# A change to a kernel

A Trainium2 kernel in raw Bass. Each change is traced through the code before it is run; then its result is given, and at the end why.

## The inputs

From the reference program:

~~~python
kernel_name = 'mk_gnn_resnorm_d1_gnn_r8_fce729'
_drawn_inputs = setup_inputs
def setup_inputs(seed: int=0):
    np.random.seed(seed)
    _w = jnp.asarray
    def _rec_inputs():
        import jax
        import jax.numpy as jnp
        _gk = jax.random.key(seed)
        x = -8.776e-05 + 1 * jax.random.normal(jax.random.fold_in(_gk, 1), (6250, 512), jnp.float32)
        _s = jax.random.randint(jax.random.fold_in(_gk, 2), (50000,), 0, 6250, jnp.int32)
        _d = jax.random.randint(jax.random.fold_in(_gk, 3), (50000,), 0, 6250, jnp.int32)
        _loop = jnp.arange(6250, dtype=jnp.int32)
        src = jnp.concatenate([_s, _d, _loop])
        dst = jnp.concatenate([_d, _s, _loop])
        _o = jnp.argsort(dst, stable=True)
        src = src[_o]
        dst = dst[_o]
        return (x, src, dst)
    x, src, dst = _rec_inputs()
    def _L0_gnn_setup():
        import jax, jax.numpy as jnp
        import numpy as np
        N_NODES = 1250
        N_EDGES = 20000
        D_IN = 512
        D_HID = 512
        D_OUT = 512
        def _gcn_norm(edge_index, n_nodes):
            loop = jnp.arange(n_nodes, dtype=edge_index.dtype)
            src = jnp.concatenate([edge_index[0], loop])
            dst = jnp.concatenate([edge_index[1], loop])
            deg = jax.ops.segment_sum(jnp.ones_like(dst, dtype=jnp.float32), dst, num_segments=n_nodes)
            dinv = jnp.where(deg > 0, jax.lax.rsqrt(jnp.maximum(deg, 1.0)), 0.0)
            norm = dinv[src] * dinv[dst]
            return (src, dst, norm)
        def _gcn_conv(x, W, b, src, dst, norm, n_nodes):
            xw = x @ W
            msg = xw[src] * norm[:, None]
            out = jax.ops.segment_sum(msg, dst, num_segments=n_nodes)
            return out + b
        key = jax.random.key(seed)
        ks = jax.random.split(key, 8)
        x = jax.random.normal(ks[0], (N_NODES, D_IN), dtype=jnp.float32)
        edge_index = jax.random.randint(ks[1], (2, N_EDGES), 0, N_NODES, dtype=jnp.int64)
        def glorot(k, fan_in, fan_out):
            s = jnp.sqrt(6.0 / (fan_in + fan_out))
            return jax.random.uniform(k, (fan_in, fan_out), dtype=jnp.float32, minval=-s, maxval=s)
        W1 = glorot(ks[2], D_IN, D_HID)
        W2 = glorot(ks[3], D_HID, D_OUT)
        W3 = glorot(ks[4], D_OUT, D_OUT)
        b1 = jnp.zeros((D_HID,), jnp.float32)
        b2 = jnp.zeros((D_OUT,), jnp.float32)
        b3 = jnp.zeros((D_OUT,), jnp.float32)
        return {'x': x, 'edge_index': edge_index, 'W1': W1, 'b1': b1, 'W2': W2, 'b2': b2, 'W3': W3, 'b3': b3}
    _L0_gnn_all = _L0_gnn_setup()
    _L0_gnn_in = {k: v for k, v in _L0_gnn_all.items() if k in ('W1', 'b1', 'W2', 'b2', 'W3', 'b3')}
    del _L0_gnn_all
    return {'x': x, 'src': src, 'dst': dst, 'L0_gnn_W1': _L0_gnn_in['W1'], 'L0_gnn_b1': _L0_gnn_in['b1'], 'L0_gnn_W2': _L0_gnn_in['W2'], 'L0_gnn_b2': _L0_gnn_in['b2'], 'L0_gnn_W3': _L0_gnn_in['W3'], 'L0_gnn_b3': _L0_gnn_in['b3']}
def setup_inputs(seed=0):
    import zlib
    import numpy as np
    out = dict(_drawn_inputs(seed))
    spreads = {'L0_gnn_b1': (0.0, 0.1), 'L0_gnn_b2': (0.0, 0.1), 'L0_gnn_b3': (0.0, 0.1)}
    factors = {}
    for name, (base, spread) in spreads.items():
        noise = np.random.default_rng([zlib.crc32(name.encode()), seed]).standard_normal(out[name].shape)
        drawn = base * np.exp(spread * noise) if base else spread * noise
        out[name] = jnp.asarray(drawn.astype(out[name].dtype))
    for name, factor in factors.items():
        out[name] = (out[name] * factor).astype(out[name].dtype)
    return out
~~~

## The kernel

This version passes the check below. Parts that the changes do not touch are left out, as marked.

~~~python
from contextlib import ExitStack
import concourse.bass as bass
from concourse import mybir
F32 = mybir.dt.float32
I32 = mybir.dt.int32
F32R = mybir.dt.float32r
BF16 = mybir.dt.bfloat16
U8 = mybir.dt.uint8
ALU = mybir.AluOpType
ACT = mybir.ActivationFunctionType
AX = mybir.AxisListType
P = 128
EPS = 1e-5
LAYERS = 3
# ... lines 15 to 19 left out
CPG = CPW * CPQ
RING_QUADS = 5
STORE_QUADS = 7
DENSE = 17
# ... lines 24 to 31 left out
BLOCK = 4
# ... lines 33 to 45 left out
def gcn_three_layers_resnorm(nc, x, src, dst, W1, b1, W2, b2, W3, b3, out):
    N, D = x.shape
# ... lines 48 to 50 left out
    LAST = N - (TILES - 1) * P
    LIST_STEPS = -(-E // (P * CPS))
# ... lines 53 to 58 left out
    TAIL_ROWS = FULL_ROWS - FULL_BLOCKS * P
    TAIL_EDGES = E - FULL_ROWS * P
    X_BATCH = 4
    LAST_WHOLE = LAST - LAST % 16
    LAST_PARTS = [(0, LAST_WHOLE), (LAST_WHOLE, LAST - LAST_WHOLE)]
# ... lines 64 to 69 stand in the diff
    CPB = GPB * LPG
    MIDS = 2 * P // LOW
    EDGES = E - N
    USED = -(-EDGES // P)
    GROUPS = -(-USED // CPG)
# ... lines 75 to 77 left out
    DENSE_GROUPS, EARLY_GROUPS = dense_groups(DENSE), dense_groups(EARLY_DENSE)
# ... lines 79 to 84 left out
    GROUP = [(layer, own) for layer in range(LAYERS) for own in range(FIRST[layer], GROUPS)]
# ... lines 86 to 88 left out
    GROUP_AT = [sum(layer < l for layer, own in GROUP) for l in range(LAYERS + 1)]
    QUAD_AT = [sum(GROUP[g][0] < l for g, a in QUAD) for l in range(LAYERS + 1)]
    QUADS_TO = [sum(h <= g for h, a in QUAD) for g in range(ALL_GROUPS)]
    LAYER_QUADS = [QUAD_AT[l + 1] - QUAD_AT[l] for l in range(LAYERS)]
    DENSE_QUADS = LAYER_QUADS[1]
    BLOCKS = (TILES - 1) // BLOCK + 1
    UNITS = BLOCKS * DENSE
    WINDOWS = DENSE * P // WINDOW
# ... lines 97 to 111 left out
    UNITS_TO = [0, DENSE_QUADS - 6, DENSE_QUADS - 24]
    LAST_TO = DENSE_QUADS - 3
    RING = STORE_QUADS * CPQ
    LOOP_TILES = TILES - 2
# ... lines 116 to 121 left out
    def unit_quads(layer):
        last = DENSE if layer == LAYERS - 1 else 0
        inner = UNITS - DENSE - last
        return ([-1] * DENSE + [UNITS_FROM + (UNITS_TO[layer] - UNITS_FROM) * k // inner for k in range(inner)]
                + [UNITS_TO[layer] + (LAST_TO - UNITS_TO[layer]) * k // DENSE for k in range(last)])
    UNIT_QUAD = [unit_quads(layer) for layer in range(LAYERS)]
    def load_quads(quads):
        at = [-1] * (BLOCK + 1)
        for b in range(2, BLOCKS):
            free = max(0, quads[(b - 1) * DENSE - 1] + 1)
            at += [free + (quads[b * DENSE] - 3 - free) * k // BLOCK for k in range(BLOCK)]
        return at
# ... lines 134 to 152 left out
    def finish_quads(layer):
        if layer > 0:
            sparse = [(first_quad(layer, LAST_GROUP[t] + 1), 0, t) for t in range(DENSE, LOOP_TILES)]
            return sorted(sparse + [(UNIT_QUAD[layer][UNITS - DENSE + t] + 1, 1, t) for t in range(DENSE)])
        ready = sorted([(first_quad(0, LAST_GROUP[t] + 1) + 2, 0, t) for t in range(EARLY_DENSE, LOOP_TILES)]
                       + [(UNIT0_QUAD[UNITS0 - EARLY_DENSE + t] + 3, 1, t) for t in range(EARLY_DENSE)])
        found, at = [], -2
        for q, late, t in ready:
            at = max(q, at + 2)
            found.append((at, late, t))
        return sorted(found)
    FINISH = [finish_quads(layer) for layer in range(LAYERS)]
    TURN_OF = [{t: k for k, (q, late, t) in enumerate(finish)} for finish in FINISH]
    def finished_at(layer, q):
        return [t for at, late, t in FINISH[layer] if at == q]
# ... lines 168 to 198 left out
    assert all(sorted(t for q, late, t in finish) == list(range(LOOP_TILES)) for finish in FINISH)
    assert all(LAST_GROUP[t] + 1 < GROUPS for t in range(LOOP_TILES)) and window_quad(WINDOWS - 1) < LAYER_QUADS[0] - 1
    assert all(q < LAYER_QUADS[layer] for layer in range(LAYERS) for q, late, t in FINISH[layer]) and EARLY[0] >= DENSE
    assert all(abs(a[0] - b[0]) > 1 for a, b in zip(FINISH[0], FINISH[0][1:])) and len(pair_of(0)) == PAIR and Y0_SLOTS == 2 * PAIR
# ... lines 203 to 208 left out
    y_dram = [nc.dram_tensor(f"y{l}_dram", [TILES * P, D], F32, kind="Internal").ap() for l in range(LAYERS)]
    with ExitStack() as ctx:
        def sb(name, shape, dt):
            return ctx.enter_context(nc.sbuf_tensor(name, shape, dt))
        def sem(name):
            return ctx.enter_context(nc.semaphore(name))
        acc = sb("acc", [P, (TILES + 1) * D], F32)
        kept = sb("kept", [P, 2, COLS], I32)
        src_idx = kept[:, 0, :]
        lo_f = kept[:, 1, :].bitcast(F32)
        idx_stage = sb("idx_stage", [P, CPS], I32)
        mask = sb("mask", [P, 2, GROUPS], F32)
        own_slot = sb("own_slot", [P, 1], F32)
        group_tile = sb("group_tile", [1, GROUPS], I32)
        mask0 = sb("mask0", [P, 2, BOUNDARY], F32)
        first_tiles = sb("first_tiles", [1, BOUNDARY], F32)
        h_sb = sb("h_sb", [P, D], F32)
        ident = sb("ident", [P, P], F32)
        ones = sb("ones", [P, P], F32)
        place_iota = sb("place_iota", [P, P], F32)
        tile_iota = sb("tile_iota", [P, TILES], F32)
        own_place = sb("own_place", [P, 1], F32)
        own_share = sb("own_share", [P, 1], F32)
        own_next = sb("own_next", [P, 1], F32)
        own_room = sb("own_room", [P, 1], F32)
        line_at = sb("line_at", [P, LINE_BLOCKS, PAIRS], F32)
        near_at = sb("near_at", [P, SHARE // NEAR], F32)
        share = sb("share", [P, 4], F32)
        line_idx = sb("line_idx", [P, LINE_BLOCKS, PAIRS], I32)
        tile_first = sb("tile_first", [P, TILES], F32)
        broken = sb("broken", [P, 13], F32)
        unordered = sb("unordered", [1, 1], I32)
# ... lines 241 to 247 stand in the diff
            row_sb = first("row_sb", [P, D], F32)
            y0_words = first("y0_words", [P, 4, D], F32)
            onehot = first("onehot", [P, STORE_QUADS, CPQ, P], F32)
            ring = first("ring", [P, RING, D], F32)
            w2_sb = first("w2_sb", [P, FB, D], F32)
            w123 = first("w123", [P, FB, D], F32)
            bias = first("bias", [P, LAYERS, D], F32)
        y_words = 2 * D
        wide0 = sb("wide0", [P, WIDE0_SLOTS, PAIR * P], F32R)
        y0_rows = sb("y0_rows", [P, 4, D], F32R)
        sb("below_dense", [P, STORE_QUADS * CPQ * P - y_words], F32)
        dense_last = sb("dense_last", [P, y_words], F32R)
        sb("ring_rows", [P, RING_QUADS * CPQ, D], F32)
        dense_first = sb("dense_first", [P, (RING - RING_QUADS * CPQ) * D], F32R)
        x_rows = sb("x_rows", [P, D], F32R)
        wide_a = sb("wide_a", [P, WIDE_SLOTS, D], F32R)
        dense_next = sb("dense_next", [P, 3 * y_words], F32R)
        above_dense = sb("above_dense", [P, D], F32R)
        assert RING - RING_QUADS * CPQ == 2 * (YSLOTS - 4) and WIDE_SLOTS == FB - 1
# ... lines 267 to 272 stand in the diff
        any_onehot = onehot[:, 0:QUADS, :, :].rearrange("p q c n -> p (q c) n")
        tmp = ring[:, 0:CPS, :].rearrange("p c d -> p (c d)")
        cut = [0]
        def carve(words):
# ... lines 277 to 299 left out
        counts_turned = h_sb[0:LIST_GROUPS, 0:2 * P]
        tile_hot = h_sb[0:LIST_GROUPS, 2 * P:2 * P + 2 * TILES].rearrange("g (k t) -> g k t", k=2)
        tile_col = h_sb[0:LIST_GROUPS, 2 * P + 2 * TILES:2 * P + 2 * TILES + 3]
# ... lines 303 to 358 left out
        y0_raw = [y0_words[:, 1, :], y0_words[:, 3, :], w2_sb[:, 2, :], w2_sb[:, 3, :]]
        a0_slots = [src_idx[:, CHUNKS:CHUNKS + PAIR * P // 4].bitcast(U8)]
        assert CHUNKS + PAIR * P // 4 <= COLS
        free_rows = y_rows[(TILES * (LAYERS - 1) - 1 - BLOCK) % YSLOTS]
        last_x = [free_rows[:, 0, :], bias[:, 2, :]]
        last_row = [row_sb, free_rows[:, 1, :]]
# ... lines 365 to 379 left out
        count_iota = row_sb[:, 0:WIDTH]
# ... lines 381 to 396 left out
        ps = ctx.enter_context(nc.psum_tensor("ps", [P, 8, 512], F32))
        ORDER_BANK, TURN_BANK, PRODUCT_BANK, DEG_BANK = 4, 4, 5, 7
        LAST_TURN_BANKS, LAST_PRODUCT_BANK = (4, 6), 2
        LIST_BANK, OWNER_BANK, HIGH_BANK = 2, 7, 0
        X_BANK, BIAS_BANK, IOTA_BANK = 4, 5, 7
# ... lines 402 to 410 left out
        x_spread = sem("x_spread")
# ... lines 412 to 469 left out
        y_ready = sem("y_ready")
        y_stored = sem("y_stored")
        y_early = sem("y_early")
        x_loaded = sem("x_loaded")
# ... lines 474 to 479 stand in the diff
        win_masks = sem("win_masks")
        win_summed = sem("win_summed")
        win_found = sem("win_found")
        win_loaded = sem("win_loaded")
# ... lines 484 to 546 left out
        def is_static(v, value):
            return isinstance(v, int) and v == value
        def node_rows(dram, t, a, rows):
            return dram[bass.ds(P * t + a, rows), :]
        def parts_of(t):
            return LAST_PARTS if is_static(t, TILES - 1) else [(0, P)]
        def parts_done(tiles):
            return 16 * (tiles + (len(LAST_PARTS) - 1 if tiles == TILES else 0))
        def tile_of(t):
            return acc[:, bass.ds(D * t, D)]
        @block.sync
        def _(sp):
# ... lines 559 to 590 left out
            for a, rows in LAST_PARTS:
# ... lines 592 to 597 left out
            def store_last_y0():
                sp.wait_ge(y0_scaled, TILES)
                sp.dma_start(node_rows(y_dram[0], TILES - 1, 0, P), acc[:, (TILES - 1) * D:TILES * D]).then_inc(y0_stored, 16)
            def store(layer, t):
                sp.wait_ge(y_ready, layer * TILES + t + 1)
                sp.dma_start(node_rows(y_dram[layer + 1], t, 0, P), acc[:, bass.ds(D * t, D)]).then_inc(y_stored, 16)
            def load_and_finish(t):
                if not is_static(t, 0):
                    sp.wait_ge(x_spread, t)
                for a, rows in parts_of(t):
                    sp.dma_start(x_sb[a:a + rows, :], node_rows(x, t, a, rows)).then_inc(x_loaded, 16)
                sp.wait_ge(o_ready, t + 1)
                for a, rows in parts_of(t):
                    sp.dma_start(node_rows(out, t, a, rows), row_sb[a:a + rows, :]).then_inc(o_stored, 16)
            def tile_work(layer, t):
                if layer < LAYERS - 1:
# ... lines 614 to 618 left out
            def load_y0(k):
# ... lines 620 to 624 left out
                sp.dma_start(y0_raw[k % Y0_SLOTS], node_rows(y_dram[0], k, 0, P)).then_inc(y0_loaded[k % Y0_SLOTS], 16)
# ... lines 626 to 659 left out
            def load_y(layer, tile):
# ... lines 661 to 663 left out
                sp.dma_start(y_rows[n % YSLOTS][:, 1, :], node_rows(y_dram[layer], source(tile), 0, P)).then_inc(y_loaded[n % YSLOTS], 16)
            def load_last_x():
                sp.wait_ge(dense_done, units_before(LAYERS - 1, BLOCKS - 1))
                sp.wait_ge(bias_spread, LAYERS - 1)
                for k in range(2):
                    t = LOOP_TILES + k
                    for a, rows in parts_of(t):
# ... lines 671 to 686 stand in the diff
                for q in range(LAYER_QUADS[0]):
                    store_a(q)
                    load_dense0(q)
                    for t in finished_at(0, q):
                        store_rows(0, t)
# ... lines 692 to 701 left out
                    load_b3()
                sp.wait_ge(y_early, 16 * BLOCK * layer)
                for k in range(1, BLOCK + 1):
                    load_y(layer, k)
# ... lines 706 to 711 stand in the diff
                for q in range(DENSE_QUADS):
                    for k in range(BLOCK + 1, TILES):
                        if LOAD_QUAD[layer][k] == q:
                            load_y(layer, k)
                    for u in range(DENSE + ASLOTS, UNITS):
                        if UNIT_QUAD[layer][u - ASLOTS] == q:
# ... lines 718 to 724 stand in the diff
                    t = LOOP_TILES + k
                    if layer < LAYERS - 1:
                        store(layer, t)
                    else:
                        sp.wait_ge(o_ready, t + 1)
                        for a, rows in parts_of(t):
                            sp.dma_start(node_rows(out, t, a, rows), last_row[k][a:a + rows, :]).then_inc(o_stored, 16)
            with order_holds(sp):
# ... lines 733 to 739 left out
                for layer in range(LAYERS):
# ... lines 741 to 749 left out
            with sp.Else():
# ... lines 751 to 757 left out
                for layer in range(LAYERS):
                    run_tiles(sp, lambda t: tile_work(layer, t))
            sp.wait_ge(o_stored, parts_done(TILES))
        @block.gpsimd
        def _(pool):
# ... lines 763 to 774 left out
            for row, by, width, base, down in rows:
                pool.iota(row, [[by, width]], base=base, channel_multiplier=down,
# ... lines 777 to 779 left out
            for row, by, width, base, down in rows:
                pool.iota(row, [[by, width]], base=base, channel_multiplier=down,
# ... lines 782 to 792 left out
            def gather(layer, s, rows, done):
                pool.indirect_dma_start(ring[:, s, :], None, y_dram[layer],
                                        bass.IndirectOffsetOnAxis(ap=rows, axis=0)).then_inc(done, 16)
# ... lines 796 to 827 left out
            def gather_any(layer, i):
                turn = pool.to_reg(layer * LIST_STEPS + 1 + i)
                rows_stored(layer)
                pool.wait_ge(any_staged, turn)
# ... lines 832 to 854 left out
        def _(pe):
# ... lines 856 to 898 left out
            at = [0]
# ... lines 900 to 990 left out
            def turn_done_tile(t):
                turn = TURN_OF[0][t]
# ... lines 993 to 997 left out
                if turn > 0:
                    pe.wait_ge(turn_copied, turn)
                    pe.wait_ge(h_ready, turn)
# ... lines 1001 to 1093 left out
            def first_layer():
                for q in range(LAYER_QUADS[0]):
# ... lines 1096 to 1105 left out
                    for t in finished_at(0, q + 1):
                        turn_done_tile(t)
                    for t in finished_at(0, q):
                        multiply_tile(TURN_OF[0][t], TURN_BANK)
# ... lines 1110 to 1114 left out
            def last_tiles(layer):
# ... lines 1116 to 1120 left out
                pe.wait_ge(h_ready, LOOP_TILES)
                for j in range(2):
                    rows = tile_of(LOOP_TILES + j)
# ... lines 1124 to 1126 left out
                for j in range(2):
                    pe.wait_ge(turn_copied, LOOP_TILES + j + 1)
# ... lines 1129 to 1142 left out
            with order_holds(pe):
# ... lines 1144 to 1148 left out
                for layer in range(LAYERS):
# ... lines 1150 to 1154 left out
            with pe.Else():
                at[0] = FB
# ... lines 1157 to 1167 left out
                for layer in range(LAYERS):
# ... lines 1169 to 1174 left out
        def _(act):
            act.wait_ge(consts_ready, CONSTS)
            act.copy(iota_ps, place_iota[:, :]).then_inc(iota_spread, 1)
            act.wait_ge(edges_turned, 1)
            act.copy(dst_f, turned[:, 0:COLS]).then_inc(dst_ready, 1)
# ... lines 1180 to 1182 left out
            def copy_weights(a, b):
                for k in range(a, b):
                    act.wait_ge(w_step, k + 1)
                    act.copy(dests[k], ps[:, 5 + k % 2, :]).then_inc(w_copied, 1)
            copy_weights(0, FB)
            act.wait_ge(deg_counted, COUNTS)
            act.copy(counts.rearrange("p (b n) -> p b n", b=COUNTS),
# ... lines 1190 to 1192 left out
            act.copy(counts_turned, ps[0:LIST_GROUPS, GROUP_BANK, 256:512]).then_inc(counts_ready, 1)
            def root():
                act.wait_ge(deg_ready, 1)
                act.activation(deg[:, 1, :], deg[:, 0, :], ACT.Sqrt).then_inc(sqrt_done, 1)
            def scale_x(t):
                act.activation(tile_of(t), tile_of(t), ACT.Copy, scale=dinv[:, t:t + 1]).then_inc(y0_scaled, 1)
            def stage_rows(t):
                if not is_static(t, 0):
                    act.wait_ge(tile_turned, t)
                act.activation(row_sb[:, :], tile_of(t), ACT.Copy).then_inc(tile_staged, 1)
            def keep_turned(t):
                act.wait_ge(tile_turned, t + 1)
                if not is_static(t, 0):
                    act.wait_ge(tile_multiplied, t)
                act.activation(turned_sb, ps[:, TURN_BANK, :], ACT.Copy).then_inc(turn_copied, 1)
            def scale_rows(layer, t, h=h_sb, turn=None):
                act.wait_ge(h_ready, (layer * TILES + 1) + (t if turn is None else turn))
                act.activation(tile_of(t), h[:, :], ACT.Copy, scale=dinv[:, bass.ds(t, 1)]).then_inc(y_ready, 1)
            def spread_bias(layer):
                if layer > 0:
                    if layer == LAYERS - 1:
                        act.wait_ge(b3_loaded, 16)
                    act.copy(ps[:, BIAS_BANK, :], bias[:, layer, :]).then_inc(bias_spread, 1)
            def spread_x(t):
                act.wait_ge(x_loaded, parts_done(TILES) if is_static(t, TILES - 1) else 16 * t + 16)
                if not is_static(t, 0):
                    act.wait_ge(ln_step, LN_STEPS * t + (2 - LN_STEPS))
                act.copy(ps[:, X_BANK, :], x_sb).then_inc(x_spread, 1)
# ... lines 1221 to 1226 stand in the diff
                    stage_rows(t)
                    keep_turned(t)
                if layer < LAYERS - 1:
                    scale_rows(layer, t)
                else:
                    spread_x(t)
                    std(t)
            def copy_slots(g):
# ... lines 1235 to 1238 left out
                act.copy(slots[0:rows, g % 2, :], ps[0:rows, g % BANKS, :]).then_inc(slots_copied, 1)
            def keep_windows(windows):
                for w in windows:
# ... lines 1242 to 1245 left out
                    act.copy(a_tiles[t % 2].rearrange("p (s n) -> p s n", n=P)[:, :, WINDOW * k:WINDOW * (k + 1)],
                             ps[:, window_bank(w), 0:WIDTH].rearrange("p (s n) -> p s n", n=WINDOW)).then_inc(win_kept, 1)
            def high_part(layer, tile):
# ... lines 1249 to 1253 left out
                act.copy(y_parts[n % YSLOTS][:, 0, :],
                         y_rows[n % YSLOTS][:, 1, :] if tile > 0 else tile_of(source(0))).then_inc(high_ready, 1)
            def high0(k):
# ... lines 1257 to 1259 left out
                act.copy(y0_high[k % Y0_SLOTS], y0_raw[k % Y0_SLOTS]).then_inc(high0_ready, 1)
            def widen_a0(u):
# ... lines 1262 to 1265 left out
                act.copy(wide0[:, u % WIDE0_SLOTS, 0:width], a0_slots[u % A0_SLOTS][:, 0:width]).then_inc(a0_ready, 1)
            def widen_a(layer, u):
# ... lines 1268 to 1272 left out
                act.copy(wide_a[:, n % WIDE_SLOTS, 0:width], a_slots[n % ASLOTS][:, 0:width]).then_inc(a_ready, 1)
            def dense_layer(layer):
                if layer == 1:
                    for k in range(2):
                        act.wait_ge(a_stored[k], 16 * ((DENSE + 1 - k) // 2))
                    act.wait_ge(tile_multiplied, TILES)
                high_part(layer, 0)
                for u in units_at(layer, -1):
# ... lines 1281 to 1300 stand in the diff
                    windows, units = windows_at(q), units0_at(q)
                    if q + 1 == QUADS_TO[g]:
                        copy_slots(g)
                    keep_windows(windows[:1 if units else 2])
                    for t in finished_at(0, q + 1):
                        keep_turned(TURN_OF[0][t])
# ... lines 1307 to 1309 left out
                    for t in finished_at(0, q):
                        scale_rows(0, t, h_sb, TURN_OF[0][t])
                    for k in splits0_at(q):
                        high0(k)
            def last_tiles(layer):
                if layer == 0:
                    act.wait_ge(dense0_done, UNITS0)
                    for k in range(2):
                        act.wait_ge(tile_turned, LOOP_TILES + k + 1)
                        act.activation(last_turned[k], ps[:, LAST_TURN_BANKS[k], :], ACT.Copy).then_inc(turn_copied, 1)
                for k in range(2):
# ... lines 1321 to 1327 stand in the diff
                act.wait_ge(x_all_loaded, 16 * (1 + len(LAST_PARTS)))
                for k in range(X_BATCHES):
                    for r in range(X_BATCH):
                        scale_x(X_BATCH * k + r)
# ... lines 1332 to 1334 left out
                for layer in range(LAYERS):
# ... lines 1336 to 1341 left out
            with act.Else():
# ... lines 1343 to 1345 left out
                act.wait_ge(x_all_loaded, 16 * (1 + len(LAST_PARTS)))
                for t in range(TILES):
                    scale_x(t)
                for layer in range(LAYERS):
# ... lines 1350 to 1352 left out
        def _(dve):
# ... lines 1354 to 1368 left out
            mark(dve.tensor_tensor(share[:, 1:2], own_share[:, :], near_dst[:, 0:1], ALU.subtract))
            mark(dve.tensor_tensor(share[:, 2:3], own_next[:, :], near_dst[:, SHARE:SHARE + 1], ALU.subtract))
            link(dve.tensor_tensor(share[:, 3:4], own_room[:, :], near_dst[:, 0:1], ALU.add))
            link(dve.tensor_scalar(owner, line_from, share[:, 1:2], None, ALU.is_ge))
            dve.scalar_tensor_tensor(out=owner, in0=line_from, scalar=share[:, 2:3], in1=owner,
                                     op0=ALU.is_lt, op1=ALU.mult).then_inc(owner_ready, 1)
# ... lines 1375 to 1387 left out
            link(dve.tensor_scalar(group_first, group_place.bitcast(I32), float(P), None, ALU.mult))
            link(dve.tensor_tensor(rel.rearrange("p (g c) -> p g c", c=LPG), used.rearrange("p (g c) -> p g c", c=LPG),
                                   group_first.unsqueeze(2).broadcast_to([P, LIST_GROUPS, LPG]), ALU.subtract))
# ... lines 1391 to 1402 left out
            def pack_ids():
                dve.wait_ge(line_found, 1)
                mark(dve.tensor_tensor(line_idx[:, :, :].rearrange("p b h -> p (b h)"),
                                       ps[:, OWNER_BANK, P // 2:P // 2 + LINE_BLOCKS * PAIRS],
                                       line_at[:, :, :].rearrange("p b h -> p (b h)"), ALU.add))
                mark(dve.scalar_tensor_tensor(out=packed, in0=here, scalar=SRC_BITS, in1=near_src,
                                              op0=ALU.logical_shift_left, op1=ALU.bitwise_or))
                mark(dve.tensor_scalar(sign, here, share[:, 0:1], None, ALU.subtract))
            def pack_moves():
# ... lines 1412 to 1414 left out
                mark(dve.tensor_tensor(ends, after, here, ALU.subtract))
            def drop_ends():
                caught_up()
                link(dve.tensor_scalar(moving, ends, -1.0, None, ALU.add))
                mark(dve.tensor_tensor(packed, packed, moving, ALU.bitwise_and))
            def check_loops():
                mark(dve.tensor_tensor(near_src, near_src, here, ALU.not_equal))
                caught_up()
                link(dve.scalar_tensor_tensor(out=near_src, in0=near_src, scalar=-1.0, in1=ends, op0=ALU.add, op1=ALU.add))
            def check_ends():
                link(dve.tensor_tensor(near_src, near_src, ends, ALU.mult))
                mark(dve.tensor_reduce(broken[:, 0:1], near_src, AX.X, ALU.max))
            def check_spread():
                spread = lists[:, 0:LIST_CHUNKS - SPAN]
                link(dve.tensor_tensor(spread, used[:, SPAN:LIST_CHUNKS], used[:, 0:LIST_CHUNKS - SPAN], ALU.subtract))
# ... lines 1430 to 1432 left out
                mark(dve.tensor_tensor(narrow[:, 0:at_line], near_dst[:, PAIR_REACH:LINE], near_dst[:, 0:at_line], ALU.subtract))
                link(dve.tensor_tensor(narrow[:, at_line:SHARE], far_dst, near_dst[:, at_line:SHARE], ALU.subtract))
                link(dve.tensor_reduce(broken[:, 10:11], narrow, AX.X, ALU.max))
                far = lists[:, 0:DENSE_CHUNKS + 2 * CPS]
                link(dve.tensor_tensor(far, used[:, 2:DENSE_CHUNKS + 2 * CPS + 2], used[:, 0:DENSE_CHUNKS + 2 * CPS], ALU.subtract))
# ... lines 1438 to 1486 left out
            link(dve.tensor_scalar(tile_col[:, 2:3], tile_col[:, 1:2], 1.0, None, ALU.add))
# ... lines 1488 to 1500 left out
            def keep_lines():
# ... lines 1502 to 1513 left out
                at = HIGH_BANK * 512 + EARLY_GROUPS * CPG
                dve.tensor_copy(first_tiles[:, :], turned[0:1, at:at + (BOUNDARY - 1) * CPG + 1:CPG]).then_inc(first_ready, 1)
                link(dve.tensor_copy(group_tile[:, :], turned[0:1, HIGH_BANK * 512:HIGH_BANK * 512 + CHUNKS:CPG]))
            def keep_groups():
# ... lines 1518 to 1520 left out
                mark(dve.tensor_tensor(line_vals.rearrange("p (w c) -> p w c", c=CPW), lo_f[:, 0:CHUNKS].rearrange("p (w c) -> p w c", c=CPW),
                                       firsts.unsqueeze(2).broadcast_to([P, CHUNKS // CPW, CPW]), ALU.subtract))
                dve.wait_ge(slots_ready, 1)
                mark(dve.tensor_scalar(slot_i, ps[:, IOTA_BANK, SLOT_AT:SLOT_AT + GROUPS], own_slot[:, 0:1], None, ALU.add))
                mark(dve.tensor_scalar(mask[:, 0, :], lows, own_place[:, 0:1], 0.5, ALU.is_le, ALU.mult))
# ... lines 1526 to 1531 left out
                dve.tensor_scalar(mask[:, 1, :], lows, own_place[:, 0:1], 0.5, ALU.is_gt, ALU.mult).then_inc(groups_ready, 1)
# ... lines 1533 to 1535 left out
                for part in range(2):
                    dve.scalar_tensor_tensor(out=mask0[:, part, :], in0=ps[:, GROUP_BANK, FIRST_AT:FIRST_AT + BOUNDARY],
                                             scalar=float(EARLY_DENSE - part), in1=mask[:, part, EARLY_GROUPS:EARLY_GROUPS + BOUNDARY],
                                             op0=ALU.is_ge, op1=ALU.mult).then_inc(mask0_ready, 1)
                dve.wait_ge(mask0_ready, 2)
            def invert_degrees(twice):
                d, root, t1 = deg[:, 0, :], deg[:, 1, :], deg[:, 2, :]
                dve.tensor_scalar(d, ps[:, DEG_BANK, 0:TILES], 1.0, None, ALU.add).then_inc(deg_ready, 1)
                dve.wait_ge(sqrt_done, 1)
                link(dve.reciprocal(root, root))
                link(dve.tensor_tensor(t1, root, root, ALU.mult))
                link(dve.tensor_tensor(t1, t1, d, ALU.mult))
                link(dve.tensor_scalar(t1, t1, -0.5, 1.5, ALU.mult, ALU.add))
                link(dve.tensor_tensor(dinv[:, :], root, t1, ALU.mult))
                dve.tensor_scalar(dinv_sum[:, :], dinv[:, :], twice, None, ALU.mult).then_inc(dinv_ready, 1)
# ... lines 1551 to 1572 left out
            def add_group(g, units=0):
# ... lines 1574 to 1582 left out
                for part in range(2):
                    rows = tile_of(t + part)
                    near = mask0[:, part, g:g + 1] if g < BOUNDARY else mask[:, part, own:own + 1]
                    dve.scalar_tensor_tensor(out=rows, in0=ps[:, PLACE_BANK, :], scalar=near,
                                             in1=rows, op0=ALU.mult, op1=ALU.add).then_inc(added, 1)
            def bias_rows(layer, t, h=h_sb, bank=PRODUCT_BANK, turn=None):
                k = t if turn is None else turn
                if layer == 0:
                    dve.wait_ge(tile_multiplied, k + 1)
                if h is h_sb and not (layer == 0 and is_static(k, 0)):
                    dve.wait_ge(y_ready, layer * TILES + k)
# ... lines 1594 to 1613 stand in the diff
                dve.wait_ge(w_loaded, 16 * 4)
                dve.wait_ge(ln_step, stats_done)
# ... lines 1616 to 1627 stand in the diff
                else:
                    norm_rows(t)
            def tiles_ready(layer):
                if layer == 0:
                    dve.wait_ge(y0_scaled, TILES)
# ... lines 1633 to 1635 left out
            def window_masks():
# ... lines 1637 to 1642 left out
                for b in range(WIN_BLOCKS):
                    if b > 0:
                        mark(dve.tensor_scalar(own_tile[:, b:b + 1], own_tile[:, 0:1], float(P // WPT * b), None, ALU.add))
                    mark(dve.tensor_scalar(own_node[:, b:b + 1], own_place[:, :], float(WINDOW), float(WINDOW * P * b), ALU.mult, ALU.add))
                dve.tensor_scalar(before_win, before_win, own_place[:, 0:1], None, ALU.is_gt).then_inc(win_masks, 1)
                caught_up()
            def find_windows():
                dve.wait_ge(win_summed, 1)
                for b in range(WIN_BLOCKS):
                    mark(dve.scalar_tensor_tensor(out=win_sums[:, 0:DENSE], in0=tile_iota[:, 0:DENSE], scalar=own_tile[:, b:b + 1],
                                                  in1=ps[:, BUILD_BANK, 0:DENSE], op0=ALU.is_equal, op1=ALU.mult))
                    mark(dve.scalar_tensor_tensor(out=win_sums[:, DENSE:2 * DENSE], in0=tile_iota[:, 0:DENSE], scalar=own_tile[:, b:b + 1],
                                                  in1=ps[:, BUILD_BANK, P:P + DENSE], op0=ALU.is_lt, op1=ALU.mult))
                    caught_up()
                    link(dve.tensor_reduce(win_first[:, b:b + 1], win_sums, AX.X, ALU.add))
                link(dve.tensor_tensor(win_first, win_first, own_node, ALU.subtract))
                mark(dve.tensor_scalar(win_limit, win_first, -1.0, float(DENSE_EDGES - HALF), ALU.mult, ALU.add))
                dve.tensor_copy(win_idx, win_first).then_inc(win_found, 1)
                caught_up()
            def value_windows():
# ... lines 1663 to 1671 left out
                link(dve.tensor_tensor(held, count_iota[:, 0:WIN_EDGES].unsqueeze(1).broadcast_to(wide), dst_win[:, :, 0:WIN_EDGES], ALU.subtract))
                for b in range(WIN_BLOCKS):
                    mark(dve.scalar_tensor_tensor(out=keep_win[:, b, :], in0=held[:, b, :], scalar=win_limit[:, b:b + 1],
                                                  in1=keep_win[:, b, :], op0=ALU.is_lt, op1=ALU.mult))
                caught_up()
                for b in range(WIN_BLOCKS):
                    mark(dve.tensor_scalar(held[:, b, :], dst_win[:, b, 0:WIN_EDGES], own_node[:, b:b + 1], None, ALU.subtract))
                caught_up()
                mark(dve.scalar_tensor_tensor(out=keep_win, in0=held, scalar=float(WINDOW), in1=keep_win, op0=ALU.is_lt, op1=ALU.mult))
                link(dve.scalar_tensor_tensor(out=v_win, in0=v_win, scalar=1.0, in1=held, op0=ALU.add, op1=ALU.add))
                caught_up()
                dve.tensor_tensor(v_win, v_win, keep_win, ALU.mult).then_inc(win_values, 1)
            def keep_columns(k):
                dve.wait_ge(win_turned, k + 1)
                columns = (v_cols, lo_cols)[k]
                for h in range(2):
                    dve.tensor_scalar(columns[:, h * WINDOWS:(h + 1) * WINDOWS], ps[:, TURN_BANKS[h], 0:WINDOWS],
                                      (-float(HALF + 1), 0.0)[k], None, ALU.add).then_inc(win_columns, 1)
                dve.wait_ge(win_columns, 2 * (k + 1))
            def stage_window(w):
                if w >= 2:
                    dve.wait_ge(win_built, w - 1)
                for h in range(2):
                    at = h * WINDOWS + w
                    dve.tensor_scalar(lo_hot[:, w % 2, h, :], v_iota[:, HALF:HALF + P], lo_cols[:, at:at + 1], None, ALU.is_equal)
                    one = dve.tensor_scalar(v_hot[:, w % 2, h, :], v_iota, v_cols[:, at:at + 1], None, ALU.is_equal)
# ... lines 1698 to 1709 left out
            def low_part(layer, tile):
                n = TILES * (layer - 1) + tile
                dve.wait_ge(high_ready, n + 1)
                dve.tensor_tensor(y_parts[n % YSLOTS][:, 1, :], y_rows[n % YSLOTS][:, 1, :] if tile > 0 else tile_of(source(0)),
                                  y_parts[n % YSLOTS][:, 0, :].bitcast(F32), ALU.subtract).then_inc(split_ready, 1)
            def low0(k):
                dve.wait_ge(high0_ready, k + 1)
                dve.tensor_tensor(y0_low[k % Y0_SLOTS], y0_raw[k % Y0_SLOTS], y0_high[k % Y0_SLOTS].bitcast(F32),
                                  ALU.subtract).then_inc(split0_ready, 1)
            def add0_unit(u, groups):
# ... lines 1720 to 1724 left out
                rows = tile_of(u % EARLY_DENSE)
                dve.scalar_tensor_tensor(out=rows, in0=ps[:, DENSE_BANKS[u % 2], :], scalar=0.5, in1=rows,
                                         op0=ALU.mult, op1=ALU.add).then_inc(dense0_added, 1)
            def add_unit(layer, u, groups):
# ... lines 1729 to 1733 left out
                rows = tile_of(u % DENSE)
                dve.scalar_tensor_tensor(out=rows, in0=ps[:, DENSE_BANKS[n % 2], :], scalar=0.5, in1=rows,
                                         op0=ALU.mult, op1=ALU.add).then_inc(dense_added, 1)
            def dense_layer(layer):
# ... lines 1738 to 1742 left out
                for q in range(DENSE_QUADS):
                    n = QUAD_AT[layer] + q
                    g, a = QUAD[n]
                    if q > 0:
                        for u in units_at(layer, q - 1):
                            add_unit(layer, u, max(GROUP_AT[layer], g - (1 if a == 0 else 0)))
                            units += 1
# ... lines 1750 to 1756 stand in the diff
                            dve.wait_ge(added, 2 * g)
# ... lines 1758 to 1766 stand in the diff
                    for u in units0_at(q - 1):
                        add0_unit(u, g - (1 if a == 0 else 0))
                    finish_quad(q)
                    for w in windows_at(q)[1:]:
# ... lines 1771 to 1773 left out
                    for t in finished_at(0, q):
                        bias_rows(0, t, h_sb, TURN_BANK, TURN_OF[0][t])
# ... lines 1776 to 1778 left out
            def last_tiles(layer):
                add_group(GROUP_AT[layer + 1] - 1, units_before(layer, BLOCKS) if layer > 0 else 0)
                dve.wait_ge(added, 2 * GROUP_AT[layer + 1])
                for k in range(2):
                    t = LOOP_TILES + k
# ... lines 1784 to 1790 stand in the diff
                n = TILES * i + t
                before = layer * LIST_STEPS * TILES
                dve.tensor_scalar(dst_off, dst_keep[:, bass.ds(CPS * i, CPS)], tile_first[:, bass.ds(t, 1)], None,
                                  ALU.subtract).then_inc(any_off, 1)
# ... lines 1795 to 1800 left out
                dve.tensor_tensor(tile_of(t), tile_of(t), ps[:, 0, :], ALU.add).then_inc(any_added, 1)
            linked = count[0]
            with order_holds(dve):
# ... lines 1804 to 1817 left out
                for layer in range(LAYERS):
# ... lines 1819 to 1824 left out
            with dve.Else():
# ... lines 1826 to 1843 left out
                for layer in range(LAYERS):
# ... lines 1845 to 1866 left out
~~~

## The check

Each version is built for the chip and then run in the instruction-level simulator with its race detector on. The run must end, and the outputs must be finite and agree with the reference within bounds. A version can fail by a data race, a semaphore race, a deadlock, NaN or inf, wrong values, a read of memory that it has not written, or a refusal by the build. The simulator fills memory that was never written with NaN and refuses most reads of bytes that still belong to an earlier tile. The race detector takes semaphore waits and drains, with what follows from them, as order. Queue order serves between TensorE's matmuls and transposes, except in the row-tile case below; on another engine it does not order a compute instruction's write after an earlier compute instruction's read, whatever the distance. It also counts as data races, when nothing orders them, two engines on one PSUM bank and 32-partition quadrant, reads included; two matmuls from different row tiles of one tiling mode into one bank and quadrant; and two Pool instructions in which different Q7 cores both read or both write the same 16 partitions, the cores being counted from each operand's start partition. A wait on an engine's compute instruction covers its earlier compute instructions. Most reads of SBUF or PSUM bytes last written under another tensor's name are refused, padding included.

## Change 1, to the kernel above

~~~diff
--- before.py
+++ after.py
@@ -64,6 +64,7 @@
     NEAR_PARTS = [(0, P - 16), (P - 16, 15)]
     X_BATCHES = (TILES - 1) // X_BATCH
     LN_STEPS = 6
+    NORM_STEPS = 5
     W_STEPS = 4 * FB + 4
     W_EARLY = 3 * FB + 2
     GPB = LIST_GROUPS // COUNTS
@@ -241,7 +242,7 @@
         dinv = sb("dinv", [P, TILES], F32)
         dinv_sum = sb("dinv_sum", [P, TILES], F32)
         deg = sb("deg", [P, 3, TILES], F32)
-        ln = sb("ln", [P, 12], F32)
+        ln = sb("ln", [P, 24], F32)
         with ExitStack() as shared:
             def first(name, shape, dt):
                 return shared.enter_context(nc.sbuf_tensor(name, shape, dt))
@@ -267,6 +268,7 @@
         wT, w23, w1_sb = (ring[:, CPS + k * FB:CPS + (k + 1) * FB, :] for k in range(3))
         w3_sb = w123
         x_sb = w2_sb[:, 0, :]
+        x_bufs = [x_sb, y0_words[:, 2, :]]
         turned_sb = w2_sb[:, 1, :]
         last_turned = [w2_sb[:, 2 + k, :] for k in range(2)]
         last_h = [h_sb, row_sb]
@@ -474,6 +476,10 @@
         last_x_loaded = sem("last_x_loaded")
         ln_step = sem("ln_step")
         std_ready = sem("std_ready")
+        x_turn_loaded = [sem(f"x_turn_loaded{k}") for k in range(2)]
+        norm_step = sem("norm_step")
+        root_ready = sem("root_ready")
+        scale_step = sem("scale_step")
         o_ready = sem("o_ready")
         o_stored = sem("o_stored")
         win_consts = sem("win_consts")
@@ -671,16 +677,16 @@
                         sp.dma_start(last_x[k][a:a + rows, :], node_rows(x, t, a, rows)).then_inc(last_x_loaded, 16)
             def load_x(k):
                 if k < LOOP_TILES:
-                    if k > 0:
-                        sp.wait_ge(x_spread, k)
-                    sp.dma_start(x_sb[:, :], node_rows(x, FINISH[LAYERS - 1][k][2], 0, P)).then_inc(x_loaded, 16)
+                    if k > 1:
+                        sp.wait_ge(x_spread, k - 1)
+                    sp.dma_start(x_bufs[k % 2], node_rows(x, FINISH[LAYERS - 1][k][2], 0, P)).then_inc(x_turn_loaded[k % 2], 16)
             def store_rows(layer, t):
                 k = TURN_OF[layer][t]
                 if layer < LAYERS - 1:
                     sp.wait_ge(y_ready, layer * TILES + k + 1)
                     sp.dma_start(node_rows(y_dram[layer + 1], t, 0, P), tile_of(t)).then_inc(y_early if t in EARLY else y_stored, 16)
                 else:
-                    load_x(k + 1)
+                    load_x(k + 2)
                     sp.wait_ge(o_ready, k + 1)
                     sp.dma_start(node_rows(out, t, 0, P), row_sb[:, :]).then_inc(o_stored, 16)
             def first_layer():
@@ -706,6 +712,7 @@
             def dense_layer(layer):
                 if layer == LAYERS - 1:
                     load_x(0)
+                    load_x(1)
                 for u in range(ASLOTS, DENSE + ASLOTS):
                     load_a(layer, u)
                 sp.wait_ge(y_stored, 16 * (TILES - BLOCK) * layer)
@@ -718,7 +725,10 @@
                             load_a(layer, u)
                     if layer == LAYERS - 1 and UNIT_QUAD[layer][UNITS - DENSE] + 1 == q:
                         load_last_x()
-                    for t in finished_at(layer, q):
+                    for t in finished_at(layer, q - (1 if layer == LAYERS - 1 else 0)):
+                        store_rows(layer, t)
+                if layer == LAYERS - 1:
+                    for t in finished_at(layer, DENSE_QUADS - 1):
                         store_rows(layer, t)
             def last_tiles(layer):
                 for k in range(2):
@@ -1221,6 +1231,15 @@
             def std(t):
                 act.wait_ge(ln_step, LN_STEPS * t + 5)
                 act.activation(ln[:, 9:10], ln[:, 8:9], ACT.Sqrt).then_inc(std_ready, 1)
+            def spread_turn(k):
+                act.wait_ge(x_turn_loaded[k % 2], 16 * (k // 2 + 1))
+                if k > 0:
+                    act.wait_ge(norm_step, NORM_STEPS * (k - 1) + 2)
+                act.copy(ps[:, X_BANK, :], x_bufs[k % 2]).then_inc(x_spread, 1)
+            def root_turn(k):
+                at = 12 * (k % 2)
+                act.wait_ge(norm_step, NORM_STEPS * (k + 1))
+                act.activation(ln[:, at + 9:at + 10], ln[:, at + 8:at + 9], ACT.Sqrt).then_inc(root_ready, 1)
             def any_work(layer, t):
                 if layer == 0:
                     act.wait_ge(any_added, any_done(0))
@@ -1281,20 +1300,27 @@
                     widen_a(layer, u)
                 for q in range(DENSE_QUADS):
                     g = QUAD[QUAD_AT[layer] + q][0]
+                    if layer == LAYERS - 1:
+                        for t in finished_at(layer, q - 1)[-1:]:
+                            root_turn(TURN_OF[layer][t])
                     for tile in splits_at(layer, q):
                         high_part(layer, tile)
                     if QUAD_AT[layer] + q + 1 == QUADS_TO[g]:
                         copy_slots(g)
                     if layer == LAYERS - 1:
-                        for t in finished_at(layer, q):
-                            spread_x(TURN_OF[layer][t])
+                        done = finished_at(layer, q)
+                        for t in done:
+                            spread_turn(TURN_OF[layer][t])
+                            if t != done[-1]:
+                                root_turn(TURN_OF[layer][t])
                     for u in units_at(layer, q + 1):
                         widen_a(layer, u)
-                    for t in finished_at(layer, q):
-                        if layer == LAYERS - 1:
-                            std(TURN_OF[layer][t])
-                        else:
+                    if layer < LAYERS - 1:
+                        for t in finished_at(layer, q):
                             scale_rows(layer, t, h_sb, TURN_OF[layer][t])
+                if layer == LAYERS - 1:
+                    for t in finished_at(layer, DENSE_QUADS - 1)[-1:]:
+                        root_turn(TURN_OF[layer][t])
             def first_layer():
                 for q in range(LAYER_QUADS[0]):
                     g = QUAD[q][0]
@@ -1321,7 +1347,7 @@
                     if layer < LAYERS - 1:
                         scale_rows(layer, LOOP_TILES + k, last_h[k])
                     else:
-                        std(LOOP_TILES + k)
+                        root_turn(LOOP_TILES + k)
             with order_holds(act):
                 root()
                 act.wait_ge(dinv_ready, 1)
@@ -1594,20 +1620,16 @@
                 dve.scalar_tensor_tensor(out=h[:, :], in0=ps[:, bank, :] if layer == 0 else tile_of(t),
                                          scalar=dinv_sum[:, bass.ds(t, 1)], in1=bias[:, 0, :] if layer == 0 else ps[:, BIAS_BANK, :],
                                          op0=ALU.mult, op1=ALU.add).then_inc(h_ready, 1)
-            def norm_rows(t, last=None, turn=None):
+            def norm_rows(t):
                 row = h_sb[:, :]
-                k = t if turn is None else turn
-                done = LN_STEPS * k
-                if not is_static(k, 0):
-                    dve.wait_ge(o_ready, k)
+                done = LN_STEPS * t
+                if not is_static(t, 0):
+                    dve.wait_ge(o_ready, t)
                 dve.scalar_tensor_tensor(out=row, in0=tile_of(t), scalar=dinv_sum[:, bass.ds(t, 1)], in1=ps[:, BIAS_BANK, :],
                                          op0=ALU.mult, op1=ALU.add).then_inc(ln_step, 1)
-                if last is None:
-                    dve.wait_ge(x_spread, k + 1)
-                elif last == 0:
-                    dve.wait_ge(last_x_loaded, 16 * (1 + len(LAST_PARTS)))
+                dve.wait_ge(x_spread, t + 1)
                 dve.wait_ge(ln_step, done + 1)
-                dve.tensor_tensor(row, row, ps[:, X_BANK, :] if last is None else last_x[last], ALU.add).then_inc(ln_step, 1)
+                dve.tensor_tensor(row, row, ps[:, X_BANK, :], ALU.add).then_inc(ln_step, 1)
                 dve.wait_ge(ln_step, done + 2)
                 dve.bn_stats(ln[:, 0:6], row).then_inc(ln_step, 1)
                 stats_done = dve.to_reg(done + 3)
@@ -1616,12 +1638,40 @@
                 dve.bn_aggr(ln[:, 6:8], ln[:, 0:6]).then_inc(ln_step, 1)
                 dve.wait_ge(ln_step, done + 4)
                 dve.tensor_scalar(ln[:, 8:9], ln[:, 7:8], EPS, None, ALU.add).then_inc(ln_step, 1)
-                dve.wait_ge(std_ready, k + 1)
+                dve.wait_ge(std_ready, t + 1)
                 dve.reciprocal(ln[:, 10:11], ln[:, 9:10]).then_inc(ln_step, 1)
                 dve.wait_ge(ln_step, done + 6)
-                if last != 1 and not is_static(k, 0):
+                if not is_static(t, 0):
+                    dve.wait_ge(o_stored, 16 * t)
+                dve.tensor_scalar(row_sb[:, :], row, ln[:, 6:7], ln[:, 10:11], ALU.subtract, ALU.mult).then_inc(o_ready, 1)
+            norm_h = [h_sb[:, :], y0_words[:, 0, :]]
+            def begin_norm(k, t, last=None):
+                h, at, done = norm_h[k % 2], 12 * (k % 2), NORM_STEPS * k
+                if k > 1:
+                    dve.wait_ge(o_ready, k - 1)
+                dve.scalar_tensor_tensor(out=h, in0=tile_of(t), scalar=dinv_sum[:, t:t + 1], in1=ps[:, BIAS_BANK, :],
+                                         op0=ALU.mult, op1=ALU.add).then_inc(norm_step, 1)
+                if last is None:
+                    dve.wait_ge(x_spread, k + 1)
+                elif last == 0:
+                    dve.wait_ge(last_x_loaded, 16 * (1 + len(LAST_PARTS)))
+                dve.wait_ge(norm_step, done + 1)
+                dve.tensor_tensor(h, h, ps[:, X_BANK, :] if last is None else last_x[last], ALU.add).then_inc(norm_step, 1)
+                dve.wait_ge(norm_step, done + 2)
+                dve.bn_stats(ln[:, at:at + 6], h).then_inc(norm_step, 1)
+                dve.wait_ge(norm_step, done + 3)
+                dve.bn_aggr(ln[:, at + 6:at + 8], ln[:, at:at + 6]).then_inc(norm_step, 1)
+                dve.wait_ge(norm_step, done + 4)
+                dve.tensor_scalar(ln[:, at + 8:at + 9], ln[:, at + 7:at + 8], EPS, None, ALU.add).then_inc(norm_step, 1)
+            def finish_norm(k, last=None):
+                h, at = norm_h[k % 2], 12 * (k % 2)
+                dve.wait_ge(root_ready, k + 1)
+                dve.reciprocal(ln[:, at + 10:at + 11], ln[:, at + 9:at + 10]).then_inc(scale_step, 1)
+                dve.wait_ge(scale_step, k + 1)
+                if last != 1 and k > 0:
                     dve.wait_ge(o_stored, 16 * k)
-                dve.tensor_scalar(row_sb[:, :] if last is None else last_row[last][:, :], row, ln[:, 6:7], ln[:, 10:11], ALU.subtract, ALU.mult).then_inc(o_ready, 1)
+                dve.tensor_scalar(row_sb[:, :] if last is None else last_row[last][:, :], h, ln[:, at + 6:at + 7], ln[:, at + 10:at + 11],
+                                  ALU.subtract, ALU.mult).then_inc(o_ready, 1)
             def rows(layer, t):
                 if layer < LAYERS - 1:
                     bias_rows(layer, t)
@@ -1750,7 +1800,11 @@
                     finish_quad(n)
                     if a == 0 and q > 0:
                         add_group(g - 1, units_before(layer, 0) + units)
-                    for t in finished_at(layer, q):
+                    if layer == LAYERS - 1:
+                        for t in finished_at(layer, q - 1)[-1:]:
+                            finish_norm(TURN_OF[layer][t])
+                    done = finished_at(layer, q)
+                    for t in done:
                         if t < DENSE:
                             dve.wait_ge(dense_added, units_before(layer, 0) + units)
                         else:
@@ -1758,9 +1812,14 @@
                         if layer < LAYERS - 1:
                             bias_rows(layer, t, turn=TURN_OF[layer][t])
                         else:
-                            norm_rows(t, turn=TURN_OF[layer][t])
+                            begin_norm(TURN_OF[layer][t], t)
+                            if t != done[-1]:
+                                finish_norm(TURN_OF[layer][t])
                     for tile in splits_at(layer, q):
                         low_part(layer, tile)
+                if layer == LAYERS - 1:
+                    for t in finished_at(layer, DENSE_QUADS - 1)[-1:]:
+                        finish_norm(TURN_OF[layer][t])
             def first_layer():
                 for q in range(LAYER_QUADS[0]):
                     g, a = QUAD[q]
@@ -1784,7 +1843,10 @@
                     if layer < LAYERS - 1:
                         bias_rows(layer, t, last_h[k], LAST_PRODUCT_BANK + k)
                     else:
-                        norm_rows(t, k)
+                        begin_norm(t, t, k)
+                if layer == LAYERS - 1:
+                    for k in range(2):
+                        finish_norm(LOOP_TILES + k, k)
             def stage_any(i):
                 dve.tensor_copy(idx_stage[:, :], src_idx[:, bass.ds(CPS * i, CPS)]).then_inc(any_staged, 1)
             def add_any(layer, i, t):
~~~

### Trace

1. Hunks in order.
   - `NORM_STEPS = 5` is new, and `ln` grows from 12 to 24 columns.
   - `x_bufs` is `w2_sb[:, 0, :]` and `y0_words[:, 2, :]`.
   - Five new semaphores: two `x_turn_loaded`, `norm_step`, `root_ready`, `scale_step`.
   - SP: `load_x` is double-buffered and runs two turns ahead. Stores in the last layer move one quad later, with a flush after the loop.
   - ACT: `spread_turn` and `root_turn` replace `spread_x` and `std` on the ordered path. The root of a quad's last tile moves to the next quad.
   - DVE: `norm_rows` keeps only the Else path. `begin_norm` and `finish_norm` are new, with `norm_h` = `h_sb` and `y0_words[:, 0, :]`. `last_tiles` begins both tiles, then finishes both.

2. Sizes. N = 6250 gives TILES = 49, LAST = 106, LOOP_TILES = 47. `ln` adds 48 bytes per partition. The SBUF total cannot be formed from the printed lines.

3. Do the counts match? `begin_norm` increments `norm_step` on the affine, the add, `bn_stats`, `bn_aggr` and the EPS add, five in all. `root_turn(k)` waits `NORM_STEPS * (k + 1)`: 5 for k=0, 120 for k=23, 245 for k=48. `finish_norm` waits `root_ready` k+1 and `scale_step` k+1, one increment each per turn. The last turns are k = 47 and 48 on both engines, so the totals reach 49.

4. X loads. Turns 0 and 1 load without a wait. `store_rows` for turn k calls `load_x(k + 2)`, which waits `x_spread` ≥ k+1, so turn k's copy out of the same buffer is complete. Turn 24 waits `x_turn_loaded[0]` ≥ 16*13 = 208, and loads 0, 2, ..., 24 number 13. Could two loads of one parity be in flight on one semaphore? Load k+2 follows spread k, which waited for load k's full count, so no. Turn 46 is the last, since `k < LOOP_TILES` stops 47 and 48.

5. X_BANK (4). ACT overwrites it for turn k after `norm_step` ≥ 5(k-1)+2, the DVE add that reads it. DVE reads it after `x_spread` ≥ k+1. The two engines never meet there. The last two tiles read `last_x` from SBUF.

6. Reuse of `norm_h` and `ln` halves. Turn k writes `norm_h[k % 2]` after `o_ready` ≥ k-1, meaning turns 0 to k-2 have finished scaling.
   - `bn_aggr`'s rewrite of columns at+6:at+8 comes after that scaling too, and so does the reciprocal's write of at+10.
   - Column at+8, read by ACT for k-2, is covered by the DVE wait on `root_ready` k-1.
   - Column at+9, written by ACT for k, follows `norm_step` 5(k+1); DVE had already waited `scale_step` k-1 for the old reciprocal.
   - The Trainium skill page on the vector engine warns that its DRAIN does not make a same-engine read-after-write safe. Each dependent step here has a wait: done+1 to done+4, then `scale_step`. The final scale reads `h` (covered by done+2) and the mean (covered by done+4).

7. First uses. Turn 0 writes `h_sb` with no wait, and turn 1 writes `y0_words[:, 0, :]` with none either. For the second, the earlier users visible are layer-0 operands under `y0_rows`. DVE has since waited for that layer's dense results, and the layer-1 chain lies between. For `y0_words[:, 2, :]`, SP has passed `sp.wait_ge(y_early, 16 * BLOCK * layer)` with layer 2, which follows layer-1 rows and hence all layer-0 PE reads. For `h_sb`, the last layer-1 reader is ACT's `scale_rows` of tile 47; splits in layer 2 make DVE wait on later ACT increments such as `high_ready`, which cover it.

8. Names. X is written by DMA as `y0_words` and copied as `y0_words`; `norm_h[1]` likewise is written before it is read. Could layer 2 also place something there? `wide_a` has FB-1 slots after `x_rows`, so it lies over `w2_sb[:, 1:]`. The Y slots are `dense_first`, `dense_last` and `dense_next`, by the assert on YSLOTS - 4. `y0_rows` is not among them. `y0_raw` names only words 1 and 3. The definition of `a_slots` is left out, so whether it touches these bytes is unseen.

9. Deadlock from the later stores. SP in quad Q runs `load_y` and `load_a`, then stores tiles of quad Q-1. `load_a` at Q presumably waits for the widening of quad-Q units, which ACT does in quad Q-1 after its `spread_turn` calls. Suppose quad Q-1 finishes turns k, k+1, k+2. Then `load_x(k + 2)` sits in store k, at SP quad Q behind that `load_a`, while ACT stands in `spread_turn(k + 2)`. That would be a cycle, so the number of tiles per quad matters.

10. Tiles per quad. Dense tiles finish at `UNIT_QUAD[...] + 1`, whose tail is (DENSE_QUADS-24) + 21*k//17. The offsets are 0, 1, 2, 3, 4, 6, ..., 19, all distinct, so there is at most one dense tile per quad. Sparse tiles finish at the quad after `LAST_GROUP[t]`. A tile holds about 100000*128/6250 = 2048 edges, or 16 chunks, several quads each. `CPQ`, `CPW` and LAST_GROUP are left out, but `add_group` spreads a group over only two tiles, so consecutive last groups should differ. Two per quad is then the maximum.

11. Two per quad, turns k and k+1 in Q-1. Load k+1 is issued in store k-1, and turn k-1 lies in quad ≤ Q-2, so SP issues it at quad ≤ Q-1, before `load_a` of Q. `finish_norm(k)` wants `o_stored` 16k, stores through k-1, again SP quad ≤ Q-1. `finish_norm(k + 1)` runs in DVE quad Q and wants store k, in SP quad Q. SP's earlier waits there rest on ACT Q-1 and PE Q-1. Those depend on DVE's `finish_quad` and add steps, which precede `finish_norm` in the quad, and on DVE steps of quad Q-1, `begin_norm` among them, which precede quad Q. No cycle closes.

12. ACT against DVE. `root_turn` of a quad's last tile now sits at the start of the next quad, later than the old `std`, so ACT waits less. It precedes `high_part` and `copy_slots`. It needs only DVE's `begin_norm` of quad q-1, whose X input comes from earlier ACT work. Of ACT, DVE's `finish_norm` at q needs only that root.

13. Tail. After the loops all three engines flush quad DENSE_QUADS-1. Then `begin_norm(47)` waits `o_ready` 46, and `begin_norm(48)` waits 47, both already met. ACT roots 47, then 48. `finish_norm(47, 0)` waits `o_stored` 16*47, all loop stores, before writing `row_sb`. Turn 48 writes `free_rows`, which needs no wait. The slots are odd 47 and even 48, disjoint in `h` and `ln`.

14. Else path. `norm_rows(t)` still matches `spread_x` and `std` on `x_loaded`, `ln_step` and `std_ready`, with LN_STEPS 6. The `o_ready` and `o_stored` waits are as before.

15. Weighing. No fault is found. The riskiest new access is the use of `y0_words` rows 0 and 2 in the last layer, closed for X by the `y_early` wait and for reuse by `dve.wait_ge(o_ready, k - 1)`. What stays open is the hidden `a_slots` placement and the hidden group table behind step 10. The forecast is a pass.

Verdict before the run: it passes the check (chance of passing: 84 in 100).

### Result

The version passed the check. It also gave the right result on a Trainium2 chip.

## Why change 1 passed

A near version failed with a semaphore race:

~~~text
SemaphoreRace: Activation (I-22917) waits for semaphore $172 x_loaded >= 432, which can be met by SP (I-1889) (incremented it to 432) and also by SP (I-1893) (incremented it to 448): on hardware the wait may pass after either.
~~~

From that version to this one:

~~~diff
--- before.py
+++ after.py
@@ -477,4 +477,5 @@
         ln_step = sem("ln_step")
         std_ready = sem("std_ready")
+        x_turn_loaded = [sem(f"x_turn_loaded{k}") for k in range(2)]
         norm_step = sem("norm_step")
         root_ready = sem("root_ready")
@@ -679,5 +680,5 @@
                     if k > 1:
                         sp.wait_ge(x_spread, k - 1)
-                    sp.dma_start(x_bufs[k % 2], node_rows(x, FINISH[LAYERS - 1][k][2], 0, P)).then_inc(x_loaded, 16)
+                    sp.dma_start(x_bufs[k % 2], node_rows(x, FINISH[LAYERS - 1][k][2], 0, P)).then_inc(x_turn_loaded[k % 2], 16)
             def store_rows(layer, t):
                 k = TURN_OF[layer][t]
@@ -1232,5 +1233,5 @@
                 act.activation(ln[:, 9:10], ln[:, 8:9], ACT.Sqrt).then_inc(std_ready, 1)
             def spread_turn(k):
-                act.wait_ge(x_loaded, 16 * k + 16)
+                act.wait_ge(x_turn_loaded[k % 2], 16 * (k // 2 + 1))
                 if k > 0:
                     act.wait_ge(norm_step, NORM_STEPS * (k - 1) + 2)
~~~

Prefetching is where this could most easily have broken. SP issues `load_x(0)` and `load_x(1)` before any store of the last layer, and store k there issues `load_x(k + 2)`, so two X loads can be in flight.

The near version counted both on `x_loaded`. ACT's turn 26 waited for 16 * 26 + 16 = 432. Load 26 brings the count to 432, but load 27 can already be in flight beside it and brings the count to 448. The message names these two increments.

The deciding rule is in the message and in the Trainium skill's DMA page: up to 16 engines add 1 each, so two DMAs in flight on one semaphore can fill each other's count. ACT could then copy `x_bufs[0]` before its load had fully landed.

The passing version increments `x_turn_loaded[k % 2]` and waits for `16 * (k // 2 + 1)`. For turn 26 that is 224, reached by loads 0, 2, ..., 26. The next load on that semaphore, 28, waits for `x_spread` ≥ 27, which ACT increments only after its own wait for load 26. One semaphore thus never has two loads in flight.

The single buffer before the change was safe on `x_loaded`: each load waited for `x_spread` of the one before.

The trace in hindsight. Step 4 decided it: it asked whether two loads of one parity can be in flight and closed that with the `x_spread` wait. Its count of 13 loads and 208 for turn 24 holds. Step 8 left the placement of `a_slots` open. Step 9 presumed the wait in `load_a`, and step 10 guessed "Two per quad is then the maximum" from group tables that are left out. Step 7 also leaned on unprinted waits for the first use of `y0_words`. The pass settles for the simulator's run that no deadlock, refused read or race arises there; the correct chip result agrees.

To carry over. When a change lets a second DMA be issued before the first has completed, check that each in-flight buffer that is waited for on its own has its own completion semaphore and that its next load waits for the consumer of its previous one.
